# Layer-norm statistics of the second batch: last quarter moved from VectorE to ScalarE, with the wait counts around it

A Trainium2 kernel in raw Bass, reviewed for correctness before it was run.

## The reference

~~~python
import numpy as np
import jax
import jax.numpy as jnp
def _softmax(x, axis=-1):
    return jax.nn.softmax(x, axis=axis)
def _gelu(x):
    return jax.nn.gelu(x, approximate=True)
def _silu(x):
    return jax.nn.silu(x)
def _sigmoid(x):
    return jax.nn.sigmoid(x)
def _layernorm(x, axis=-1, eps=1e-05):
    m = jnp.mean(x, axis=axis, keepdims=True)
    v = jnp.var(x, axis=axis, keepdims=True)
    return (x - m) / jnp.sqrt(v + eps)
def _scatter_add(tgt, idx, src, axis=0):
    return tgt.at[idx].add(src)
def _segment_sum(src, seg, n):
    return jax.ops.segment_sum(src, seg, n)
kernel_name = 'mk_xattn_ffn_d1_seqx_r2_4f4bd9'
def setup_inputs(seed: int=0):
    np.random.seed(seed)
    _w = jnp.asarray
    def _rec_inputs():
        import jax
        import jax.numpy as jnp
        _rk = jax.random.key(seed)
        x = -0.000125 + 0.9999 * jax.random.normal(jax.random.fold_in(_rk, 1), (8, 512, 2048), jnp.float32)
        _lenS = 512 - jax.random.randint(jax.random.fold_in(_rk, 7), (8,), 0, max(1, 512 // 4) + 1, jnp.int32)
        _lenS2 = 512 - jax.random.randint(jax.random.fold_in(_rk, 8), (8,), 0, max(1, 512 // 4) + 1, jnp.int32)
        _ctx_4096P = jax.random.normal(jax.random.fold_in(_rk, 11), (8, 16, 2048), jnp.float32)
        _ctx_4096c = jax.random.dirichlet(jax.random.fold_in(_rk, 511), 0.3 * jnp.ones((16,), jnp.float32), (8, 512))
        _ctx_4096t = jnp.einsum('bsk,bkd->bsd', _ctx_4096c, _ctx_4096P)
        _ctx_4096t = _ctx_4096t * jax.lax.rsqrt(jnp.mean(jnp.square(_ctx_4096t)) + 1e-12) * 0.953939
        ctx_4096 = -1.52775e-05 + 0.999936 * (_ctx_4096t + 0.3 * jax.random.normal(jax.random.fold_in(_rk, 611), (8, 512, 2048), jnp.float32))
        return (x, ctx_4096)
    x, ctx_4096 = _rec_inputs()
    def _L0_xattn_setup():
        import jax, jax.numpy as jnp
        import numpy as np
        H = 8
        C = 2
        def _autocorrelation(Q, K, V):
            B, L, D = Q.shape
            d = D // H
            q = Q.reshape(B, L, H, d).transpose(0, 2, 1, 3)
            k = K.reshape(B, L, H, d).transpose(0, 2, 1, 3)
            v = V.reshape(B, L, H, d).transpose(0, 2, 1, 3)
            qf = jnp.fft.fft(q, axis=2)
            kf = jnp.fft.fft(k, axis=2)
            corr = jnp.fft.ifft(qf * jnp.conj(kf), axis=2).real
            topk = int(C * np.log(L))
            w, idx = jax.lax.top_k(corr.transpose(0, 1, 3, 2), topk)
            w = jax.nn.softmax(w, axis=-1)
            pos = jnp.arange(L)[:, None]
            out = jnp.zeros_like(v)
            for i in range(topk):
                g = jnp.minimum(idx[:, :, None, :, i] + pos, L - 1)
                out = out + w[:, :, None, :, i] * jnp.take_along_axis(v, g, axis=2)
            return out.transpose(0, 2, 1, 3).reshape(B, L, D)
        key = jax.random.key(seed)
        k1, k2, k3 = jax.random.split(key, 3)
        B, L, D = (16, 256, 2048)
        Q = jax.random.normal(k1, (B, L, D), dtype=jnp.float32)
        K = jax.random.normal(k2, (B, L, D), dtype=jnp.float32)
        V = jax.random.normal(k3, (B, L, D), dtype=jnp.float32)
        return {'Q': Q, 'K': K, 'V': V}
    _L0_xattn_all = _L0_xattn_setup()
    _L0_xattn_in = {k: v for k, v in _L0_xattn_all.items() if k in ()}
    del _L0_xattn_all
    def _L0_ffn_setup():
        import jax, jax.numpy as jnp
        import numpy as np
        IN_F = 2048
        OUT_F = 2048
        RANK = 8
        NUM_EXPERTS = 64
        TOP_K = 16
        ROUTER_DIM = 16
        ALPHA = 32
        SCALING = ALPHA / TOP_K
        BOTTLENECK = NUM_EXPERTS * RANK
        key = jax.random.key(seed)
        ks = jax.random.split(key, 5)
        x = jax.random.normal(ks[0], (4, 2048, IN_F), dtype=jnp.float32)
        bound_a = float(np.sqrt(6.0 / IN_F))
        A_w = jax.random.uniform(ks[1], (BOTTLENECK, IN_F), jnp.float32, -bound_a, bound_a)
        B_w = jax.random.normal(ks[2], (OUT_F, BOTTLENECK), dtype=jnp.float32) * 0.02
        Wq_w = jax.random.normal(ks[3], (ROUTER_DIM, IN_F), dtype=jnp.float32) * 0.02
        keys = jax.random.normal(ks[4], (NUM_EXPERTS, ROUTER_DIM), dtype=jnp.float32) * 0.01
        return {'x': x, 'A_w': A_w, 'B_w': B_w, 'Wq_w': Wq_w, 'keys': keys}
    _L0_ffn_all = _L0_ffn_setup()
    _L0_ffn_in = {k: v for k, v in _L0_ffn_all.items() if k in ('A_w', 'B_w', 'Wq_w', 'keys')}
    del _L0_ffn_all
    return {'x': x, 'ctx_4096': ctx_4096, 'L0_ffn_A_w': _L0_ffn_in['A_w'], 'L0_ffn_B_w': _L0_ffn_in['B_w'], 'L0_ffn_Wq_w': _L0_ffn_in['Wq_w'], 'L0_ffn_keys': _L0_ffn_in['keys']}
def reference(x, ctx_4096, L0_ffn_A_w, L0_ffn_B_w, L0_ffn_Wq_w, L0_ffn_keys):
    import jax
    import jax.numpy as jnp
    def _L0_xattn_ref(Q, K, V):
        import jax, jax.numpy as jnp
        import numpy as np
        H = 8
        C = 2
        def _autocorrelation(Q, K, V):
            B, L, D = Q.shape
            d = D // H
            q = Q.reshape(B, L, H, d).transpose(0, 2, 1, 3)
            k = K.reshape(B, L, H, d).transpose(0, 2, 1, 3)
            v = V.reshape(B, L, H, d).transpose(0, 2, 1, 3)
            qf = jnp.fft.fft(q, axis=2)
            kf = jnp.fft.fft(k, axis=2)
            corr = jnp.fft.ifft(qf * jnp.conj(kf), axis=2).real
            topk = int(C * np.log(L))
            w, idx = jax.lax.top_k(corr.transpose(0, 1, 3, 2), topk)
            w = jax.nn.softmax(w, axis=-1)
            pos = jnp.arange(L)[:, None]
            out = jnp.zeros_like(v)
            for i in range(topk):
                g = jnp.minimum(idx[:, :, None, :, i] + pos, L - 1)
                out = out + w[:, :, None, :, i] * jnp.take_along_axis(v, g, axis=2)
            return out.transpose(0, 2, 1, 3).reshape(B, L, D)
        return _autocorrelation(Q, K, V)
    def _L0_ffn_ref(x, A_w, B_w, Wq_w, keys):
        import jax, jax.numpy as jnp
        import numpy as np
        IN_F = 2048
        OUT_F = 2048
        RANK = 8
        NUM_EXPERTS = 64
        TOP_K = 16
        ROUTER_DIM = 16
        ALPHA = 32
        SCALING = ALPHA / TOP_K
        BOTTLENECK = NUM_EXPERTS * RANK
        q = jnp.einsum('bsd,rd->bsr', x, Wq_w)
        scores = jnp.einsum('bsr,er->bse', q, keys)
        top_vals, top_idx = jax.lax.top_k(scores, TOP_K)
        top_w = jax.nn.softmax(top_vals, axis=-1)
        gate = jnp.sum(jax.nn.one_hot(top_idx, NUM_EXPERTS, dtype=top_w.dtype) * top_w[..., None], axis=-2)
        z = jnp.einsum('bsd,nd->bsn', x, A_w)
        z = z.reshape(*z.shape[:-1], NUM_EXPERTS, RANK)
        z_gated = (z * gate[..., None]).reshape(*z.shape[:-2], BOTTLENECK)
        out = jnp.einsum('bsn,on->bso', z_gated, B_w) * SCALING
        return out
    x = x + _L0_xattn_ref(_layernorm(x, axis=-1), ctx_4096, ctx_4096)
    x = x + _L0_ffn_ref(_layernorm(x, axis=-1), L0_ffn_A_w, L0_ffn_B_w, L0_ffn_Wq_w, L0_ffn_keys)
    return x
_drawn_inputs = setup_inputs
def setup_inputs(seed=0):
    import zlib
    import numpy as np
    out = dict(_drawn_inputs(seed))
    spreads = {}
    factors = {}
    for name, (base, spread) in spreads.items():
        noise = np.random.default_rng([zlib.crc32(name.encode()), seed]).standard_normal(out[name].shape)
        drawn = base * np.exp(spread * noise) if base else spread * noise
        out[name] = jnp.asarray(drawn.astype(out[name].dtype))
    for name, factor in factors.items():
        out[name] = (out[name] * factor).astype(out[name].dtype)
    return out
~~~

## The kernel before

This version passed the check below.

Parts that the change does not touch are left out, as marked.

~~~python
from contextlib import ExitStack
import numpy as np
import concourse.bass as bass
from concourse import mybir
F32 = mybir.dt.float32
F32R = mybir.dt.float32r
ALU = mybir.AluOpType
ACT = mybir.ActivationFunctionType
B, L, D = 8, 512, 2048
P = 128
CH = 512
GPB = D // CH
GROUPS = B * GPB
LT = L // P
CT = CH // P
TOPK = 12
NEG = -3.0e38
EPS = 1e-5
NFFN, EXPERTS, RANK, RDIM, TOPE = 512, 64, 8, 16, 16
SCALING = 2.0
TOKENS = B * L
TT = TOKENS // P
KD = D // P
KN = NFFN // P
PARTS = 8
RING = 4
ROWS = np.concatenate([np.arange(P), 511 - np.arange(P), 255 - np.arange(P), 256 + np.arange(P)])
LAST_ROW = P
def transform_tables():
    H = L // 2
# ... lines 31 to 105 left out
def build_program(nc, x, ctx, a_w, b_w, wq_w, keys, tables, out):
    with ExitStack() as st:
        place = [st]
        def sb(name, shape, dt=F32):
            return place[0].enter_context(nc.sbuf_tensor(name, shape, dt))
        def under(name, shape):
            with nc.sbuf_tensor(name, shape, F32) as buf:
                return buf
        def ps(name, shape):
            return place[0].enter_context(nc.psum_tensor(name, shape, F32))
        def sem(name):
            return st.enter_context(nc.semaphore(name))
        ident, pace = sb("ident", [P, P]), sb("pace", [P, 32])
        sum_x, square_x = sb("sum_x", [P, LT, GPB]), sb("square_x", [P, LT, GPB])
        total_x, near_mean = sb("total_x", [P, 3, LT]), sb("near_mean", [P, LT])
        bn_x, norm_x = sb("bn_x", [P, LT, GPB, 6]), [sb(f"norm_x{n}", [P, LT, 2]) for n in range(2)]
        rstd2, shift2 = sb("rstd2", [P, TT]), sb("shift2", [P, TT])
        early = ExitStack()
        place[0] = early
        xfs, v_cyc, v_neg = [None, None], [None, None], [None, None]
        xfs[0], half_fold, stat_in = sb("xf0", [P, 4, CH]), sb("half_fold", [P, 4, CH]), sb("stat_in", [P, LT, CH])
        xfs[1], vf = sb("xf1", [P, 4, CH]), sb("vf", [P, 4, CH])
        fwd, v_last = sb("fwd", [P, 13, P]), sb("v_last", [P, CH])
        v_cyc[0], v_neg[0] = sb("v_cyc0", [P, 6, CH]), sb("v_neg0", [P, 6, CH])
        p_f, lags = sb("p_f", [P, 4, CH]), sb("lags", [P, L])
        sb("apart", [P, CH])
        e, pick = sb("e", [P, CT, L]), sb("pick", [P, CT, L])
        v_neg[1], v_cyc[1] = sb("v_neg1", [P, 6, CH]), sb("v_cyc1", [P, 6, CH])
        w_sb, w_cyc = sb("w_sb", [P, LT, CH]), sb("w_cyc", [P, 4, CH])
        wts = sb("wts", [P, 12, P])
        sb("apart2", [P, 20, P])
        prod = sb("prod", [P, 2, 4, CH])
        r_f, back = sb("r_f", [P, 8, CH]), sb("back", [P, 12, P])
        att_sb = sb("att_sb", [P, 4, CH])
        ones, rstd, shift = sb("ones", [P, 2]), sb("rstd", [P, LT]), sb("shift", [P, LT])
        consts = sb("consts", [P, 1 + 2 * LT])
        top, exp_top = sb("top", [P, CT, 16]), sb("exp_top", [P, CT, TOPK])
        neg_max, exp_sum, inv_sum = sb("neg_max", [P, CT]), sb("exp_sum", [P, CT]), sb("inv_sum", [P, CT])
        evac_ps = [ps(f"evac{s}", [P, CH]) for s in range(2)]
        lag_ps = [ps(f"lag{s}", [P, L]) for s in range(2)]
        pair_ps = ps("pair", [P, 4, CH])
        early.close()
        place[0] = st
# ... lines 149 to 161 left out
        zt_hi, zt_lo = sb("zt_hi", [P, KN, P], F32R), sb("zt_lo", [P, KN, P], F32R)
        b_in = under("b_in", [P, 4, KN, 512])
        b_lo, b_hi = sb("b_lo", [P, 4, KN, 512], F32R), sb("b_hi", [P, 4, KN, 512], F32R)
        tp_ps = [ps(f"tp{n}", [P, 4, P]) for n in range(2)]
        z_ps, sc_ps, zt_ps = ps("z", [P, NFFN]), ps("score_sums", [P, 512]), ps("zt", [P, KN, P])
        out_ps = [ps(f"out{n}", [P, 512]) for n in range(2)]
        tp_ps.append(ps("tp2", [P, 4, P]))
        tp_ps.append(zt_ps)
        start_loaded = [sem(f"start_loaded{n}") for n in range(GPB)]
        tables_loaded, fwd_loaded, x0_half = sem("tables_loaded"), sem("fwd_loaded"), sem("x0_half")
        stat_loaded, stat_used = sem("stat_loaded"), sem("stat_used")
        stat_summed, near_done, var_step = sem("stat_summed"), sem("near_done"), sem("var_step")
        norm_step, root_done, norm_ready = sem("norm_step"), sem("root_done"), sem("norm_ready")
        consts_set, squares_summed = sem("consts_set"), sem("squares_summed")
        x_loaded = [sem(f"x_loaded{n}") for n in range(2)]
        v_loaded, last_loaded, normed = sem("v_loaded"), sem("last_loaded"), sem("normed")
        v1_loaded = sem("v1_loaded")
        x_half, x_ready, v_half, v_ready = sem("x_half"), sem("x_ready"), sem("v_half"), sem("v_ready")
        evac_ready, evac_act, evac_dve, minus_done = sem("evac_ready"), sem("evac_act"), sem("evac_dve"), sem("minus_done")
        dc_scaled, dc_ready, dc_put = sem("dc_scaled"), sem("dc_ready"), sem("dc_put")
        w_copied, cyc_folded, edges_done = sem("w_copied"), sem("cyc_folded"), sem("edges_done")
        last_copied, z_part = sem("last_copied"), sem("z_part")
        pair_ready, prod_ready, add_done = sem("pair_ready"), sem("prod_ready"), sem("add_done")
        lag_ready, cos_copied, lag_folded, low_copied, corr_summed = (
            sem("lag_ready"), sem("cos_copied"), sem("lag_folded"), sem("low_copied"), sem("corr_summed"))
# ... lines 187 to 213 left out
        def quarter(r, off):
            return (3 + r + off) % GPB, (3 + r + off) // GPB
        def at_group(arr, k, r, off):
            q, later = quarter(r, off)
            return arr[bass.ds(k + later, 1), :, :, q * CH:(q + 1) * CH].rearrange("o p j c -> (o p) j c")
        def turned(l):
            return (pair_ps[:, 2, :], evac_ps[0][:], pair_ps[:, 3, :], evac_ps[1][:])[l]
# ... lines 221 to 248 left out
        W_BLOCKS = (2, 3, 0, 1)
        W_FOLDS = 12
        W_ORDER = (1, 0, 2, 3)
        LAST_ORDER = (1, 0, 3, 2)
        W_EDGES = 3
        CYC_FOLDS = 4
        def folded_of(g, t):
            return first_folded if g == GROUPS - 1 and t < 2 else w_folded
        NORM_OPS = 5
        NORM_STEPS = LT + 1
# ... lines 259 to 266 left out
        HALVES = (slice(0, D // 2), slice(D // 2, D))
# ... lines 268 to 295 left out
        def _(sp):
# ... lines 297 to 300 left out
            def load_last(k, r, off):
                q, later = quarter(r, off)
                row = ctx[bass.ds(k + later, 1), LAST_ROW:LAST_ROW + 1, q * CH:(q + 1) * CH].rearrange("o p c -> (o p) c")
                sp.dma_start(v_last[:], row.broadcast_to((P, CH))).then_inc(last_loaded, 16)
            def load_stat(k, r, dst, signal):
                sp.dma_start(dst, x_t[bass.ds(k + 2, 1), :, :, r * CH:(r + 1) * CH]
                             .rearrange("o p j c -> (o p) j c")).then_inc(signal, 16)
            for q, buf in enumerate((e[:], pick[:], p_f[:], r_f[:, 4:8, :])):
                load_stat(-2, q, buf, start_loaded[q])
                if q == 1:
# ... lines 311 to 313 left out
            load_last(-1, 1, 0)
            load_stat(-1, 0, stat_in[:], stat_loaded)
            sp.dma_start(att_sb[:], at_group(ctx_t, -1, 1, 1)).then_inc(v1_loaded, 16)
            sp.dma_start(lags[:], tables["lags"]).then_inc(tables_loaded, 16)
# ... lines 318 to 320 left out
            def body(k, r, a, b, f, s):
                i = 4 * k + 3 + r
                if is_step(i, 0):
                    sp.wait_ge(stat_used, LT * 2)
                    load_stat(-1, 1, stat_in[:], stat_loaded)
                if i + 2 < GROUPS:
                    sp.wait_ge(pair_ready, pair_x(i, 1) + 1)
                    load_x(k, r, 2)
                if is_step(i, 1):
                    sp.wait_ge(stat_loaded, 48)
                    load_stat(-1, 3, r_f[:, 0:4, :], stat_loaded)
                if f:
                    if not is_step(i, 1):
                        sp.wait_ge(evac_ready, evac_neg(i, 3) + 1)
                        load_v(k, r, 2 if is_step(i, 0) else 1)
                    sp.wait_ge(dc_scaled, i + 1)
                    sp.wait_ge(evac_dve, 2 * i + 2)
                    load_last(k, r, 1)
                for g in (2,) if is_step(i, 0) else (4,) if is_step(i, 1) else (i + 3,):
                    if g < GPB * (B - 1):
                        sp.wait_ge(stat_used, LT * (g + 1))
                        load_stat(g // GPB - 1, g % GPB, stat_in[:], stat_loaded)
                if is_step(i, GROUPS - 1):
                    last_group(i)
                if is_step(i, GROUPS):
                    last_step(i)
                    load_others(0, 2, 1)
                if b:
                    sp.wait_ge(att_done, i)
                    sp.dma_start(at_group(att_t, k, r, -1), att_sb[:]).then_inc(stored, 16)
            def load_part(n):
                sp.dma_start(part_of(n, a_in, b_in), a_w[n] if n < 4 else b_w[n - 4]).then_inc(part_loaded[n], 16)
            def load_rows(k, j, h):
# ... lines 354 to 358 left out
                    sp.wait_ge(c_added, 2 * t + h)
                sp.dma_start(cin[:], at_tile(out_halves, RING * k + partner(j))[:, HALVES[h]]).then_inc(cin_loaded, 16)
                if not (is_step(t, 0) and h == 0):
                    sp.wait_ge(x2_added, 2 * t + h)
                sp.dma_start(xin[:], at_tile(x_halves, t)[:, HALVES[h]]).then_inc(xin_loaded, 16)
            def store_half(u, r, h):
                sp.wait_ge(out_taken, out_at(u - 1, 2 * h + 1) + 1)
                to = at_tile(out_eighths, u - 1, 8) if h == 0 else at_tile(out_quarters, u - 1, 4)
                sp.dma_start(to[:, HALVES[h]], rows[r][:, HALVES[h]]).then_inc(out_stored, 16)
            def last_group(i):
                sp.wait_ge(stored, 16 * GPB)
                sp.wait_ge(pair_ready, pair_x(i - 1, 1) + 1)
                sp.wait_ge(stat_used, LT * (1 + GPB * (B - 1)))
                for h in range(2):
                    load_rows(0, 0, h)
                load_others(0, 0, 0)
                sp.wait_ge(v_ready, i + 1)
                for h in range(2):
                    load_rows(0, 1, h)
                sp.wait_ge(pair_ready, pair_x(i, 1) + 1)
                load_part(0)
                sp.wait_ge(evac_dve, 2 * i + 2)
                sp.wait_ge(dc_ready, i + 1)
                load_part(1)
                load_part(2)
# ... lines 384 to 426 left out
        def _(pe):
# ... lines 428 to 650 left out
            def tile_step(u, k, r, a, b, f):
# ... lines 652 to 668 left out
                if a:
# ... lines 670 to 673 left out
                    for kt in range(KD):
                        if (is_step(u, 0) or is_step(u, 1)) and kt % 4 == 0:
                            pe.wait_ge(tp_hi, tp_at(u, kt // 4) + 1)
                            pe.wait_ge(tp_lo, tp_at(u, kt // 4) + 1)
# ... lines 678 to 723 left out
        def _(dve):
            held = [0]
            def hold(sem_, value):
                dve.wait_ge(sem_, value)
                nc.vector.memset(pace[:, held[0] % 32:held[0] % 32 + 1], 0.0)
                held[0] += 1
            def statistics(src, q, n, tiles=range(LT)):
                for j in tiles:
                    op = nc.vector.bn_stats(bn_x[:, j, q, :], src[:, j, :])
                    if n is not None:
                        op.then_inc(stat_used, 1)
            def means(m):
                for j in range(LT):
                    nc.vector.bn_aggr(norm_x[0][:, j, :], bn_x[:, j, :, :].rearrange("p g s -> p (g s)")).then_inc(norm_step, 1)
            def later_sums(m):
                dve.wait_ge(stat_used, LT * (GPB * m + 1))
                dve.wait_ge(norm_ready, NORM_OPS * m)
                nc.vector.tensor_reduce(norm_x[0][:, :, 0], sum_x[:], mybir.AxisListType.X, ALU.add).then_inc(norm_step, 1)
                nc.vector.tensor_reduce(total_x[:, 0, :], square_x[:], mybir.AxisListType.X, ALU.add).then_inc(squares_summed, 1)
            def first_normalizers():
                mv, y = norm_x
                near, root = y[:, :, 0], y[:, :, 1]
                dve.wait_ge(consts_set, 3)
                dve.wait_ge(norm_step, NORM_STEPS)
                nc.vector.tensor_tensor(near, near, root, ALU.mult).then_inc(norm_ready, 1)
                dve.wait_ge(norm_ready, 1)
                nc.vector.tensor_tensor(near, near, root, ALU.mult).then_inc(norm_ready, 1)
                dve.wait_ge(norm_ready, 2)
# ... lines 752 to 762 left out
                nc.vector.tensor_tensor(xf[:, 0:2, :], half_fold[:, 0:4:2, :], half_fold[:, 1:4:2, :], ALU.add)
                nc.vector.tensor_tensor(xf[:, 2:4, :], half_fold[:, 0:4:2, :], half_fold[:, 1:4:2, :], ALU.subtract).then_inc(x_ready, 1)
            def invert(m):
                dve.wait_ge(root_done, 3 * m + 3)
                nc.vector.reciprocal(norm_x[1][:, :, 1], norm_x[1][:, :, 1]).then_inc(norm_step, 1)
            nc.vector.memset(pace[:], 0.0)
            for q, buf in enumerate((e[:], pick[:], p_f[:], r_f[:, 4:8, :])):
                dve.wait_ge(start_loaded[q], 16)
                statistics(buf, q, 0 if q == GPB - 1 else None)
            hold(stat_used, LT)
            means(0)
            invert(0)
            first_normalizers()
            first_fold()
            mean2, root2, near2 = norm_x[0][:, 0, :], norm_x[1][:, 0, 0:1], norm_x[1][:, 0, 1:2]
            bn_x2 = bn_x[:, 0, :, :]
            def part_low(n):
                dve.wait_ge(part_hi, n + 1)
                nc.vector.tensor_tensor(part_of(n, a_lo, b_lo), part_of(n, a_in, b_in), part_of(n, a_hi, b_hi).bitcast(F32),
                                        ALU.subtract).then_inc(part_lo, 1)
            def tile_low(t, q):
                dve.wait_ge(tp_hi, tp_at(t, q) + 1)
                part = slice(4 * q, 4 * q + 4)
                nc.vector.tensor_tensor(xt[:, 1, part, :], tp_ps[bank_of(t, q)][:], xt[:, 0, part, :].bitcast(F32),
                                        ALU.subtract).then_inc(tp_lo, 1)
# ... lines 788 to 791 left out
            def tile_mean(t):
                hold(stat2_step, 9 * t + 4)
                nc.vector.bn_aggr(mean2, bn_x2.rearrange("p g s -> p (g s)")).then_inc(stat2_step, 1)
                dve.wait_ge(stat2_step, 9 * t + 5)
                nc.vector.tensor_scalar(root2, mean2[:, 1:2], EPS, None, ALU.add).then_inc(stat2_step, 1)
# ... lines 797 to 809 left out
            def body(k, r, a, b, f, s):
                i = 4 * k + 3 + r
                cur, before = (r + 1) % 2, r % 2
                def products(idx, pair, vs, cos_plus=0.0, sin_plus=0.0):
                    c_ps, s_ps = (pair_ps[:, 2 * pair + part, :].unsqueeze(1).broadcast_to((P, 2, CH)) for part in range(2))
                    slot = prod[:, pair, :, :]
                    if not (isinstance(idx, int) and idx < 2):
# ... lines 817 to 867 left out
                def topk(t, stage):
                    if stage == 0:
                        hold(corr_summed, corr_at(i, t, 1))
                        op = nc.vector.max(top[:, t, 0:8], e[:, t, :])
                    elif stage == 1:
# ... lines 873 to 878 left out
                    elif stage == 3:
                        hold(topk_step[t], topk_at(i, 2))
                        op = nc.vector.max(top[:, t, 8:16], pick[:, t, :])
                    elif stage == 4:
                        dve.wait_ge(topk_step[t], topk_at(i, 3))
                        op = nc.vector.memset(top[:, t, TOPK:16], NEG)
                    else:
                        if t == 0:
                            dve.wait_ge(evac_act, 6 * i + 6)
                        hold(topk_step[t], topk_at(i, 4))
                        op = nc.vector.match_replace(left_in(t), top[:, t, 8:16], pick[:, t, :], NEG)
                    op.then_inc(topk_step[t], 1)
# ... lines 891 to 904 left out
                def choose_last():
                    topk_stages((2, 3), (4,))
                    if is_step(i, 0):
                        topk_stages((2, 3), (5,))
                        dve.wait_ge(stat_loaded, 48)
                        statistics(stat_in, 2, 2, (0,))
                        for t in (2, 3):
                            choose(t)
# ... lines 913 to 917 left out
                if is_step(i, 0):
                    dve.wait_ge(stat_loaded, 16)
                    statistics(stat_in, 0, 0)
                if a:
                    for n in range(2):
                        dve.wait_ge(pair_ready, pair_x(i, n) + 1)
                        dve.wait_ge(evac_act, 6 * i + 2 * n + 2)
                        dve.wait_ge(minus_done, 4 * i + n + 1)
                        products(prod_x(i, n), n, v_cyc[cur][:, 3 * n:3 * n + 3, :])
                        if n == 0 and not (is_step(i, 0) or is_step(i, 1)):
                            evac_sin(0)
                    if s and r == 3 and k + 2 == 1:
                        hold(stat_used, LT * (1 + GPB))
                        dve.wait_ge(norm_ready, NORM_OPS)
                        means(1)
                    if is_step(i, 0):
                        add_constant()
                        evac_sin(0)
                        dve.wait_ge(stat_loaded, 32)
                        statistics(stat_in, 1, 1)
                    else:
                        evac_sin(1)
                    if not (is_step(i, 0) or is_step(i, 1)):
                        add_constant()
                last_step = is_step(i, GROUPS)
# ... lines 943 to 950 left out
                            nc.vector.tensor_tensor(w_cyc[:, 2 * h + part, :], turned_last(2 * part), w_sb[:, 2 * part + 1, :], op).then_inc(cyc_folded, 1)
                    tile_mean(0)
                elif b:
                    dve.wait_ge(w_copied, LT * (i - 1) + 2)
                    for part in range(2):
                        if part == 1:
                            dve.wait_ge(w_copied, LT * i)
                        for h, op in enumerate((ALU.add, ALU.subtract)):
                            nc.vector.tensor_tensor(w_cyc[:, 2 * h + part, :], turned(2 * part), w_sb[:, 2 * part + 1, :], op).then_inc(cyc_folded, 1)
                if is_step(i, 1):
                    add_constant()
                    statistics(stat_in, 2, 2, (1, 2, 3))
                    dve.wait_ge(stat_loaded, 64)
                    statistics(r_f, 3, 3)
                woven = a and b and not is_step(i, 1)
                if is_step(i, 0):
                    sums_of((0, 1))
                elif woven:
                    sums_of((0, 1))
                if b:
                    for n in range(4):
                        blk = W_BLOCKS[n]
                        if last_step and n == 1:
                            tile_normalizer(0)
                        dve.wait_ge(pair_ready, pair_w(i, n) + 1)
                        if n == 0:
# ... lines 977 to 1144 left out
        def _(act):
            def norm(k, r, off, tiles, src=None):
                for j in tiles:
                    t = slice(j, j + 1)
                    part = xfs[(3 + r + off) % 2][:, j, :]
                    nc.scalar.activation(part, part if src is None else src[:, j, :], ACT.Identity, bias=shift[:, t], scale=rstd[:, t]).then_inc(normed, 1)
            def norm_inputs(k, r, off):
                g = 4 * k + 3 + r + off
                act.wait_ge(x_loaded[g % 2], 16 * (g // 2))
                act.wait_ge(norm_ready, NORM_OPS * (k + quarter(r, off)[1]) + NORM_OPS)
            def row_sums(g):
                act.wait_ge(stat_loaded, 16 * (g + 1))
                if g % GPB == 0:
                    act.wait_ge(norm_step, NORM_STEPS * (g // GPB) + LT)
                for j in range(LT):
                    nc.scalar.activation(stat_in[:, j, :], stat_in[:, j, :], ACT.Copy, scale=1.0 / D,
                                         accum_out=sum_x[:, j, g % GPB:g % GPB + 1]).then_inc(stat_summed, 1)
                if g % GPB == 0:
                    act.wait_ge(stat_summed, LT * (g + 1 - GPB))
                    nc.scalar.activation(near_mean[:], sum_x[:, :, 0], ACT.Copy, scale=-float(GPB)).then_inc(near_done, 1)
            def row_squares(g):
                act.wait_ge(stat_summed, LT * (g + 1 - GPB))
                act.wait_ge(near_done, g // GPB)
                for j in range(LT):
                    nc.scalar.activation(stat_in[:, j, :], stat_in[:, j, :], ACT.Square, bias=near_mean[:, j:j + 1], scale=float(D),
                                         accum_out=square_x[:, j, g % GPB:g % GPB + 1]).then_inc(stat_used, 1)
            def root(m):
                mv, y = norm_x
                act.wait_ge(norm_step, NORM_STEPS * m + LT)
                nc.scalar.activation(y[:, :, 0], mv[:, :, 1], ACT.Identity, bias=consts[:, 0:1], scale=-0.5).then_inc(root_done, 1)
                nc.scalar.activation(mv[:, :, 0], mv[:, :, 0], ACT.Copy, scale=-1.0).then_inc(root_done, 1)
                act.wait_ge(root_done, 3 * m + 1)
                nc.scalar.activation(y[:, :, 1], y[:, :, 0], ACT.Sqrt, scale=-2.0).then_inc(root_done, 1)
            def part_high(n):
                act.wait_ge(part_loaded[n], 16)
                nc.scalar.activation(part_of(n, a_hi, b_hi), part_of(n, a_in, b_in), ACT.Copy).then_inc(part_hi, 1)
            def tile_high(t, q):
                n = tp_at(t, q)
                act.wait_ge(tp_ready, n + 1)
                nc.scalar.activation(xt_full[:, q, :, :], tp_ps[bank_of(t, q)][:], ACT.Copy).then_inc(tp_full, 1)
                act.wait_ge(tp_full, n + 1)
                nc.scalar.activation(xt[:, 0, 4 * q:4 * q + 4, :], xt_full[:, q, :, :], ACT.Copy).then_inc(tp_hi, 1)
            def tile_root(t):
                act.wait_ge(stat2_step, 9 * t + 6)
                nc.scalar.activation(norm_x[1][:, 0, 1:2], norm_x[1][:, 0, 0:1], ACT.Sqrt).then_inc(root2_done, 1)
            def norm_tile(t, slot):
                act.wait_ge(norm2_ready, 2 * t + 2)
                col = bass.ds(t, 1)
                nc.scalar.activation(xn[:], rows[slot][:], ACT.Identity, bias=shift2[:, col],
                                     scale=rstd2[:, col]).then_inc(xn_ready, 1)
            act.wait_ge(consts_set, 3)
            nc.scalar.activation(inv_sum[:, 0:1], consts[:, 1:2], ACT.Sqrt)
# ... lines 1197 to 1199 left out
            def body(k, r, a, b, f, s):
                i = 4 * k + 3 + r
                cur, before = (r + 1) % 2, r % 2
                def evac_from(bank, n, dst):
                    act.wait_ge(evac_ready, n + 1)
                    nc.scalar.activation(dst, evac_ps[bank][:], ACT.Copy).then_inc(evac_act, 1)
                def minus(dst, src, n):
                    act.wait_ge(evac_act, n)
                    nc.scalar.activation(dst, src, ACT.Copy, scale=-1.0).then_inc(minus_done, 1)
                def copy_even():
                    act.wait_ge(pair_ready, pair_out(i, 0) + 1)
                    if not is_step(i, 1):
                        act.wait_ge(stored, 16 * (i - 1))
                    nc.scalar.activation(att_sb[:, 2:4, :], pair_ps[:, 0:2, :], ACT.Copy).then_inc(even_copied, 1)
                def weigh(g, t):
                    act.wait_ge(inv_done, CT * g + t + 1)
                    act.wait_ge(picked, CT * g + t + 1)
                    nc.scalar.activation(e[:, t, :], e[:, t, :], ACT.Copy, scale=inv_sum[:, t:t + 1]).then_inc(weighted, 1)
                def edges(g, tiles):
                    for t in tiles:
                        act.wait_ge(weighted, CT * g + t + 1)
                        first, second, third, fourth = (e[:, t, n * P:n * P + 1] for n in range(4))
                        nc.scalar.activation(third, third, ACT.Identity, bias=first, scale=-1.0).then_inc(edges_done, 1)
                        nc.scalar.activation(pick[:, t, P:P + 1], second, ACT.Identity, bias=fourth).then_inc(edges_done, 1)
                        nc.scalar.activation(pick[:, t, 3 * P:3 * P + 1], fourth, ACT.Identity, bias=second, scale=-1.0).then_inc(edges_done, 1)
                def lag_copies(tiles):
                    for t in tiles:
                        act.wait_ge(lag_ready, CT * i + t + 1)
                        nc.scalar.activation(e[:, t, 0:2 * P], lag_ps[t % 2][:, 0:2 * P], ACT.Copy).then_inc(cos_copied, 1)
                    for t in tiles:
                        act.wait_ge(lag_folded, corr_at(i, t, 1))
                        nc.scalar.activation(e[:, t, 2 * P:L].rearrange("p (h n) -> p h n", n=P),
                                             lag_ps[t % 2][:].rearrange("p (h s n) -> p h s n", s=2, n=P)[:, :, 1, :],
                                             ACT.Copy).then_inc(low_copied, 1)
                def big_exp(g, t):
                    act.wait_ge(topk_step[t], topk_at(g, 2))
                    nc.scalar.activation(e[:, t, :], e[:, t, :], ACT.Exp, bias=neg_max[:, t:t + 1]).then_inc(exp_done, 1)
                def top_exp(g, t):
                    act.wait_ge(topk_step[t], topk_at(g, 3))
                    nc.scalar.activation(exp_top[:, t, :], top[:, t, 0:TOPK], ACT.Exp, bias=neg_max[:, t:t + 1],
                                         accum_out=exp_sum[:, t:t + 1]).then_inc(exp_done, 1)
                if a:
                    if b and not is_step(i, 1):
# ... lines 1243 to 1272 left out
                if a:
# ... lines 1274 to 1278 left out
                    if not is_step(i, 0):
                        act.wait_ge(picked, CT * (i - 1) + 3)
                    nc.scalar.activation(lag_ps[0][0:1, :], v_last[0:1, :], ACT.Copy, scale=float(L)).then_inc(dc_scaled, 1)
                    minus(v_neg[cur][:, 2, :], v_neg[cur][:, 0, :], 6 * i + 5)
                    if is_step(i, 0):
                        lag_copies((0, 1))
                    evac_from(0, evac_neg(i, 2), v_neg[cur][:, 3, :])
                    minus(v_neg[cur][:, 5, :], v_neg[cur][:, 3, :], 6 * i + 6)
                if b:
                    for n, l in enumerate(W_ORDER) if not is_step(i, GROUPS) else ((0, 1), (2, 3)):
                        act.wait_ge(evac_ready, evac_wt(i, n) + 1)
                        nc.scalar.activation(w_sb[:, l, :], turned_last(l) if is_step(i, GROUPS) else turned(l), ACT.Copy).then_inc(w_copied, 1)
                if a and not is_step(i, 0):
                    lag_copies((0, 1))
                if s and r == 3:
                    root(k + 2)
                if i + 2 < GROUPS and r != 3:
                    norm_inputs(k, r, 2)
                    norm(k, r, 2, range(LT))
                if i > 1 and i + 2 < GPB * (B - 1):
                    row_sums(i + 2)
                    row_squares(i + 2)
                if i + 2 < GROUPS and r == 3:
                    norm_inputs(k, r, 2)
                    norm(k, r, 2, range(LT))
# ... lines 1304 to 1317 left out
                if b:
                    act.wait_ge(add_done, prod_w(i, 2) + 1)
                    act.wait_ge(dc_ready, i)
                    nc.scalar.activation(r_f[0:1, 0, :], v_cyc[before][0:1, 0, :], ACT.Copy).then_inc(dc_put, 1)
                if a:
                    big_exp(i, 1)
# ... lines 1324 to 1348 left out
            def tile_step(u, k, r, a, b, f):
                def copy_queries():
                    act.wait_ge(q_ready, 4 * u + 4)
                    if b:
                        act.wait_ge(sc_ready, u)
                    nc.scalar.activation(q_sb[:], sc_ps[:, 0:P], ACT.Copy).then_inc(q_copied, 1)
                def zt_high():
                    act.wait_ge(zt_ready, u)
                    if not is_step(u, 1):
                        act.wait_ge(out_ready, out_at(u - 2, 3) + 1)
                    nc.scalar.activation(zt_hi[:], zt_ps[:], ACT.Copy).then_inc(zt_hi_done, 1)
                def exponentials():
                    act.wait_ge(route_step, 5 * u + 3)
                    if b:
                        act.wait_ge(gate_ready, u)
                    nc.scalar.activation(score_exp[:], scores[:], ACT.Exp, bias=best_neg[:]).then_inc(gate_exp, 1)
                    act.wait_ge(route_step, 5 * u + 4)
                    nc.scalar.activation(best_exp[:], best[:], ACT.Exp, bias=best_neg[:], accum_out=gate_sum[:]).then_inc(gate_exp, 1)
                if a:
                    copy_queries()
                if is_step(u, 0):
# ... lines 1370 to 1372 left out
                    for q in range(4):
                        n = tp_at(1, q)
                        act.wait_ge(tp_ready, n + 1)
                        nc.scalar.activation(xt_full[:, q, :, :], tp_ps[q][:], ACT.Copy).then_inc(tp_full, 1)
                        if q < 3:
                            act.wait_ge(z_part, q + 1)
                        else:
                            act.wait_ge(z_ready, 1)
                        act.wait_ge(tp_full, n + 1)
                        nc.scalar.activation(xt[:, 0, 4 * q:4 * q + 4, :], xt_full[:, q, :, :], ACT.Copy).then_inc(tp_hi, 1)
                    exponentials()
                    part_high(4)
# ... lines 1385 to 1410 left out
        def _(pool):
# ... lines 1412 to 1454 left out
            def variance(m):
                mean, var = norm_x[0][:, :, 0], norm_x[0][:, :, 1]
                squares, off, off_square = (total_x[:, n, :] for n in range(3))
                done = 3 * (m - 2)
                pool.wait_ge(norm_step, NORM_STEPS * m + 1)
                nc.gpsimd.tensor_tensor(off, mean, near_mean[:], ALU.add).then_inc(var_step, 1)
                pool.wait_ge(squares_summed, m - 1)
# ... lines 1462 to 1464 left out
                pool.wait_ge(var_step, done + 3)
                nc.gpsimd.tensor_tensor(var, squares, off_square, ALU.subtract).then_inc(norm_step, LT - 1)
            def normalizers(m):
                mv, y = norm_x
                near, root = y[:, :, 0], y[:, :, 1]
                ready = NORM_OPS * m
                pool.wait_ge(norm_step, NORM_STEPS * (m + 1))
                nc.gpsimd.tensor_tensor(near, near, root, ALU.mult).then_inc(norm_ready, 1)
                pool.wait_ge(norm_ready, ready + 1)
# ... lines 1474 to 1501 left out
            nc.gpsimd.tensor_tensor(vf[:, 2:4, :], first[:, 0:4:2, :], first[:, 1:4:2, :], ALU.subtract).then_inc(v_ready, 1)
            second = r_f[:, 4:8, :]
            pool.wait_ge(x_ready, 1)
            pool.wait_ge(v1_loaded, 16)
            nc.gpsimd.tensor_tensor(second[:, 0:2, :], att_sb[:, 0:4:2, :], att_sb[:, 1:4:2, :], ALU.add)
            nc.gpsimd.tensor_tensor(second[:, 2:4, :], att_sb[:, 0:4:2, :], att_sb[:, 1:4:2, :], ALU.subtract).then_inc(v_half, 1)
            def body(k, r, a, b, f, s):
# ... lines 1509 to 1540 left out
                if is_step(i, GROUPS - 1):
                    add_half(0, 0, 0, 0)
                if f:
                    if b:
                        end_fold_x(i + 1)
                    if not is_step(i, 0):
                        begin_fold_v(i + 1)
                if b:
                    if not is_step(i, 1):
                        pool.wait_ge(pair_ready, pair_out(i - 1, 1) + 1)
                    for n in range(4):
                        blk = W_BLOCKS[n]
                        add_products(prod_w(i, n), n % 2, r_f[:, 2 * blk:2 * blk + 2, :])
                        if n == 0 and f:
                            middle_fold_v(i + 1)
                        if n == 2 and f:
                            third_fold_v(i + 1)
                        if n == 0 and s and r == 3:
                            pool.wait_ge(normed, LT * (i + 2))
                            normalizers(k + 2)
                if is_step(i, GROUPS - 1):
                    add_half(0, 0, 0, 1)
                if is_step(i, GROUPS):
                    add_half(1, 0, 1, 1)
                if f and not is_step(i, 0):
# ... lines 1566 to 1578 left out
_INS = ["x", "ctx_4096", "L0_ffn_A_w", "L0_ffn_B_w", "L0_ffn_Wq_w", "L0_ffn_keys"]
# ... lines 1580 to 1593 left out
def kernel(**inputs):
# ... lines 1595 to 1600 left out
    for name in _INS:
        a = _np.ascontiguousarray(laid_out(name, _np.asarray(inputs[name])))
        arrays[f"in_{name}_dram"] = a
        args.append(nc.dram_tensor(f"in_{name}_dram", a.shape, _mybir.dt.from_np(a.dtype), kind="ExternalInput").ap())
    for name, a in transform_tables().items():
        arrays[f"table_{name}_dram"] = a
        tabs[name] = nc.dram_tensor(f"table_{name}_dram", a.shape, _mybir.dt.float32, kind="ExternalInput").ap()
    out = nc.dram_tensor("out_0_dram", (B, L, D), _mybir.dt.float32, kind="ExternalOutput").ap()
# ... lines 1609 to 1612 left out
~~~

## The change

The change takes the statistics of the fourth channel quarter of batch 1 off VectorE, which is busy in step 1, and computes them on ScalarE. `last_quarter()` scales and sums each row to get the mean, then squares the centred rows and sums them. The results go straight into a `(count, mean, count*variance)` record in `bn_x`, whose count VectorE presets to 512, and `bn_aggr` then reads seven records instead of eight. The thresholds on `stat_used` drop by one quarter, and the next load into `stat_in` no longer waits for the fourth quarter.

~~~diff
--- before.py
+++ after.py
@@ -117,8 +117,9 @@
             return st.enter_context(nc.semaphore(name))
         ident, pace = sb("ident", [P, P]), sb("pace", [P, 32])
         sum_x, square_x = sb("sum_x", [P, LT, GPB]), sb("square_x", [P, LT, GPB])
         total_x, near_mean = sb("total_x", [P, 3, LT]), sb("near_mean", [P, LT])
+        minus_mean = sb("minus_mean", [P, LT])
         bn_x, norm_x = sb("bn_x", [P, LT, GPB, 6]), [sb(f"norm_x{n}", [P, LT, 2]) for n in range(2)]
         rstd2, shift2 = sb("rstd2", [P, TT]), sb("shift2", [P, TT])
         early = ExitStack()
         place[0] = early
@@ -170,8 +171,9 @@
         start_loaded = [sem(f"start_loaded{n}") for n in range(GPB)]
         tables_loaded, fwd_loaded, x0_half = sem("tables_loaded"), sem("fwd_loaded"), sem("x0_half")
         stat_loaded, stat_used = sem("stat_loaded"), sem("stat_used")
         stat_summed, near_done, var_step = sem("stat_summed"), sem("near_done"), sem("var_step")
+        count_set, quarter_meant, quarter_used = sem("count_set"), sem("quarter_meant"), sem("quarter_used")
         norm_step, root_done, norm_ready = sem("norm_step"), sem("root_done"), sem("norm_ready")
         consts_set, squares_summed = sem("consts_set"), sem("squares_summed")
         x_loaded = [sem(f"x_loaded{n}") for n in range(2)]
         v_loaded, last_loaded, normed = sem("v_loaded"), sem("last_loaded"), sem("normed")
@@ -337,9 +339,9 @@
                     sp.wait_ge(evac_dve, 2 * i + 2)
                     load_last(k, r, 1)
                 for g in (2,) if is_step(i, 0) else (4,) if is_step(i, 1) else (i + 3,):
                     if g < GPB * (B - 1):
-                        sp.wait_ge(stat_used, LT * (g + 1))
+                        sp.wait_ge(stat_used, LT * min(g + 1, GPB) if is_step(i, 0) or is_step(i, 1) else LT * g)
                         load_stat(g // GPB - 1, g % GPB, stat_in[:], stat_loaded)
                 if is_step(i, GROUPS - 1):
                     last_group(i)
                 if is_step(i, GROUPS):
@@ -367,9 +369,9 @@
                 sp.dma_start(to[:, HALVES[h]], rows[r][:, HALVES[h]]).then_inc(out_stored, 16)
             def last_group(i):
                 sp.wait_ge(stored, 16 * GPB)
                 sp.wait_ge(pair_ready, pair_x(i - 1, 1) + 1)
-                sp.wait_ge(stat_used, LT * (1 + GPB * (B - 1)))
+                sp.wait_ge(stat_used, LT * GPB * (B - 1))
                 for h in range(2):
                     load_rows(0, 0, h)
                 load_others(0, 0, 0)
                 sp.wait_ge(v_ready, i + 1)
@@ -732,12 +734,13 @@
                     op = nc.vector.bn_stats(bn_x[:, j, q, :], src[:, j, :])
                     if n is not None:
                         op.then_inc(stat_used, 1)
             def means(m):
+                records = 6 * GPB if m == 0 else 6 * GPB - 3
                 for j in range(LT):
-                    nc.vector.bn_aggr(norm_x[0][:, j, :], bn_x[:, j, :, :].rearrange("p g s -> p (g s)")).then_inc(norm_step, 1)
+                    nc.vector.bn_aggr(norm_x[0][:, j, :], bn_x[:, j, :, :].rearrange("p g s -> p (g s)")[:, 0:records]).then_inc(norm_step, 1)
             def later_sums(m):
-                dve.wait_ge(stat_used, LT * (GPB * m + 1))
+                dve.wait_ge(stat_used, LT * GPB * m)
                 dve.wait_ge(norm_ready, NORM_OPS * m)
                 nc.vector.tensor_reduce(norm_x[0][:, :, 0], sum_x[:], mybir.AxisListType.X, ALU.add).then_inc(norm_step, 1)
                 nc.vector.tensor_reduce(total_x[:, 0, :], square_x[:], mybir.AxisListType.X, ALU.add).then_inc(squares_summed, 1)
             def first_normalizers():
@@ -771,8 +774,9 @@
                 statistics(buf, q, 0 if q == GPB - 1 else None)
             hold(stat_used, LT)
             means(0)
             invert(0)
+            nc.vector.memset(bn_x[:, :, GPB - 1, 0:1], float(CH)).then_inc(count_set, 1)
             first_normalizers()
             first_fold()
             mean2, root2, near2 = norm_x[0][:, 0, :], norm_x[1][:, 0, 0:1], norm_x[1][:, 0, 1:2]
             bn_x2 = bn_x[:, 0, :, :]
@@ -926,9 +930,10 @@
                         products(prod_x(i, n), n, v_cyc[cur][:, 3 * n:3 * n + 3, :])
                         if n == 0 and not (is_step(i, 0) or is_step(i, 1)):
                             evac_sin(0)
                     if s and r == 3 and k + 2 == 1:
-                        hold(stat_used, LT * (1 + GPB))
+                        hold(quarter_used, LT)
+                        dve.wait_ge(stat_used, LT * GPB)
                         dve.wait_ge(norm_ready, NORM_OPS)
                         means(1)
                     if is_step(i, 0):
                         add_constant()
@@ -959,10 +964,8 @@
                             nc.vector.tensor_tensor(w_cyc[:, 2 * h + part, :], turned(2 * part), w_sb[:, 2 * part + 1, :], op).then_inc(cyc_folded, 1)
                 if is_step(i, 1):
                     add_constant()
                     statistics(stat_in, 2, 2, (1, 2, 3))
-                    dve.wait_ge(stat_loaded, 64)
-                    statistics(r_f, 3, 3)
                 woven = a and b and not is_step(i, 1)
                 if is_step(i, 0):
                     sums_of((0, 1))
                 elif woven:
@@ -1167,8 +1170,20 @@
                 act.wait_ge(near_done, g // GPB)
                 for j in range(LT):
                     nc.scalar.activation(stat_in[:, j, :], stat_in[:, j, :], ACT.Square, bias=near_mean[:, j:j + 1], scale=float(D),
                                          accum_out=square_x[:, j, g % GPB:g % GPB + 1]).then_inc(stat_used, 1)
+            def last_quarter():
+                act.wait_ge(count_set, 1)
+                act.wait_ge(stat_loaded, 64)
+                for j in range(LT):
+                    nc.scalar.activation(r_f[:, j, :], r_f[:, j, :], ACT.Copy, scale=1.0 / CH,
+                                         accum_out=bn_x[:, j, GPB - 1, 1:2]).then_inc(quarter_meant, 1)
+                act.wait_ge(quarter_meant, LT)
+                nc.scalar.activation(minus_mean[:], bn_x[:, :, GPB - 1, 1], ACT.Copy, scale=-1.0).then_inc(quarter_meant, 1)
+                act.wait_ge(quarter_meant, LT + 1)
+                for j in range(LT):
+                    nc.scalar.activation(r_f[:, j, :], r_f[:, j, :], ACT.Square, bias=minus_mean[:, j:j + 1], scale=float(CH),
+                                         accum_out=bn_x[:, j, GPB - 1, 2:3]).then_inc(quarter_used, 1)
             def root(m):
                 mv, y = norm_x
                 act.wait_ge(norm_step, NORM_STEPS * m + LT)
                 nc.scalar.activation(y[:, :, 0], mv[:, :, 1], ACT.Identity, bias=consts[:, 0:1], scale=-0.5).then_inc(root_done, 1)
@@ -1287,8 +1302,10 @@
                 if b:
                     for n, l in enumerate(W_ORDER) if not is_step(i, GROUPS) else ((0, 1), (2, 3)):
                         act.wait_ge(evac_ready, evac_wt(i, n) + 1)
                         nc.scalar.activation(w_sb[:, l, :], turned_last(l) if is_step(i, GROUPS) else turned(l), ACT.Copy).then_inc(w_copied, 1)
+                if is_step(i, 1):
+                    last_quarter()
                 if a and not is_step(i, 0):
                     lag_copies((0, 1))
                 if s and r == 3:
                     root(k + 2)
@@ -1549,8 +1566,10 @@
                     if not is_step(i, 1):
                         pool.wait_ge(pair_ready, pair_out(i - 1, 1) + 1)
                     for n in range(4):
                         blk = W_BLOCKS[n]
+                        if is_step(i, 1) and n == 2:
+                            pool.wait_ge(quarter_used, LT)
                         add_products(prod_w(i, n), n % 2, r_f[:, 2 * blk:2 * blk + 2, :])
                         if n == 0 and f:
                             middle_fold_v(i + 1)
                         if n == 2 and f:
~~~

## The check

The check is the build for the chip, then a run in the instruction-level simulator with its race detector on. The run must end, and the outputs must be finite and agree with the reference within bounds. The ways it can end:

A. it passes
B. a data race: two accesses to the same memory (SBUF, PSUM or DRAM) that nothing orders, a PSUM bank conflict among them
C. a semaphore race: a wait that different increments can meet, or an increment or clear that is not ordered with a wait and can change what the wait sees
D. deadlock or hang: instructions wait on each other for ever, whether the build finds the cycle, the simulator stops, or the run times out
E. NaN or inf turns up in an output or on the way
F. wrong values: finite, but they differ from the reference by more than the check allows
G. a read of memory that was never written or still holds another tile's data, or an access out of bounds
H. the build refuses the kernel: no space, an operand or instruction that the hardware rules do not allow, or a check of the builder such as low-precision accumulation
I. the chip stops the program with an error

## The review, before the run

**`stat_used` counts.** Batch 0 gives 4. Quarters g0, g1 and g2 of batch 1 bring it to 8, 12 and 16. The four increments of g3 are gone, so a later g ends at `LT*(g+1)`.
- Loading g2 at step 0 waits for `4*min(3,4)` = 12. Loading g4 at step 1 waits for `4*min(5,4)` = 16. Loading g5 at i=2 waits for 20. Each means the previous tenant of `stat_in` has been read.
- `later_sums` waits for 16m, and `last_group` waits for 112, the count after g27. Both agree.
- The first ScalarE increments, from `row_squares(4)`, come after `row_sums(4)` waits for `norm_step` 9. That needs `means(1)`, so they cannot meet VectorE's own wait for 16.

**`bn_x`.** The `memset` of the count follows `invert(0)`, whose `root_done` wait passes through ScalarE's wait on `norm_step` 4. The reads of `means(0)` are therefore finished.
- ScalarE waits for `count_set` before writing fields 1 and 2. VectorE holds on `quarter_used` 4 before `means(1)`, which also covers the count.
- The slice `[:, 0:21]` keeps fields 18 to 20 and drops the stale odd record. `tile_mean` later uses all 24 fields, after its own `bn_stats` writes.

**`r_f[:, 0:4, :]`.** The load of g3 fills it and ScalarE rewrites it in place. Pool then writes blocks 0 and 1 at n = 2 and 3 of `W_BLOCKS`. The new `pool.wait_ge(quarter_used, LT)` at n == 2 precedes both; n = 0 and 1 touch only slots 4 to 7.

**ScalarE chain.** `quarter_meant` 4 precedes the negation, and 5 precedes the squares. The arithmetic is `512*(x/512) - mean`, squared and summed, which is count times variance. Unequal counts of 256 and 512 rely on `bn_aggr` weighting its records; this is a small doubt.

**Deadlock.** Before `last_quarter`, ScalarE needs nothing that waits for `quarter_used`. SP issues g3 early in step 1. No cycle appears.

**`stat_loaded`, the place that deserves the least trust.** One semaphore serves all the loads g0, g1, g2 and so on, each adding 16. The design works only if two such loads are never in flight together.
- g1 and g2 are issued after `stat_used` shows that the earlier quarter was consumed, hence landed.
- g3 goes to another buffer and has no such wait, so SP has an explicit `sp.wait_ge(stat_loaded, 48)` before it.
- g4 was protected by its old wait for `stat_used` 20. That count included VectorE's `statistics(r_f, 3, 3)`, which ran after `dve.wait_ge(stat_loaded, 64)`.

The new wait for g4 is 16, which VectorE reaches with `statistics(stat_in, 2, 2, (1, 2, 3))`. That depends only on g2. The other SP waits between the two loads are `dc_scaled` 2 and `evac_dve` 4. ScalarE raises `dc_scaled` before it reaches `last_quarter`, and VectorE's evacuations do not read g3 either. SP can therefore issue g4 with g3 still in flight.

Both transfers add to `stat_loaded` from 48. ScalarE's `act.wait_ge(stat_loaded, 64)` could be met by 10 increments of g3 and 6 of g4. It would then read an `r_f` that has not fully landed. The Trainium skill's page on DMA states this case: completions from a later transfer can fill the count of an earlier one, and the same queue does not order them.

Even if g3 lands first in the simulated timing, no edge orders g4's increments after ScalarE's wait for 64. The rest of the kernel separates such loads: `start_loaded[q]`, `x_loaded[2]`, and `v1_loaded` beside `v_loaded`. An SP wait for `stat_loaded` 64 before g4, or a separate semaphore for g3, would close it.

**Space.** One [128, 4] tile and three semaphores are added; a refusal is unlikely.

Chances: A 8%, B 5%, C 78%, D 2%, E 1%, F 3%, G 1%, H 2%, I 0%.

Forecast: C

## The result

The version failed with a semaphore race.

~~~text
SemaphoreRace: SP (I-85) increments semaphore 107:stat_loaded from 64 to 80 and is not ordered after Activation (I-12362)'s wait for it >= 64, which can be met by SP (I-80) (incremented it to 64) and also by this update: on hardware the wait may pass after either.
~~~

## The repair

A later version passed the same check. Against the failing version:

~~~diff
--- before.py
+++ after.py
@@ -334,19 +334,21 @@
                 if f:
                     if not is_step(i, 1):
                         sp.wait_ge(evac_ready, evac_neg(i, 3) + 1)
                         load_v(k, r, 2 if is_step(i, 0) else 1)
                     sp.wait_ge(dc_scaled, i + 1)
                     sp.wait_ge(evac_dve, 2 * i + 2)
                     load_last(k, r, 1)
                 for g in (2,) if is_step(i, 0) else (4,) if is_step(i, 1) else (i + 3,):
                     if g < GPB * (B - 1):
-                        sp.wait_ge(stat_used, LT * min(g + 1, GPB) if is_step(i, 0) or is_step(i, 1) else LT * g)
+                        sp.wait_ge(stat_used, LT * 3 if is_step(i, 0) else LT * g)
+                        if is_step(i, 1):
+                            sp.wait_ge(quarter_used, LT)
                         load_stat(g // GPB - 1, g % GPB, stat_in[:], stat_loaded)
                 if is_step(i, GROUPS - 1):
                     last_group(i)
                 if is_step(i, GROUPS):
                     last_step(i)
                     load_others(0, 2, 1)
                 if b:
                     sp.wait_ge(att_done, i)
                     sp.dma_start(at_group(att_t, k, r, -1), att_sb[:]).then_inc(stored, 16)
~~~

## Why

`stat_loaded` is shared by all the quarter loads of the later batches, each adding 16. Counted from the code, g0 brings it to 16, g1 to 32 and g2 to 48. In step 1 SP issues g3 into `r_f` (`load_stat(-1, 3, r_f[:, 0:4, :], stat_loaded)`), which brings it to 64, and then g4 into `stat_in`, which brings it to 80. These are the two updates in the message: I-80 takes the semaphore to 64 and I-85 from 64 to 80. The waiter is `act.wait_ge(stat_loaded, 64)` in `last_quarter()`.

In the old version g4 waited for `LT * (g + 1)` = 20 on `stat_used`. The last four of those 20 came from `statistics(r_f, 3, 3)`, which VectorE ran after `dve.wait_ge(stat_loaded, 64)`. The count of 20 therefore meant that the only shown consumer had already passed its wait for 64.

The change deletes those two VectorE lines and moves the consumer to ScalarE, which reports on `quarter_used`. The threshold for g4 becomes `LT * min(g + 1, GPB)` = 16. VectorE reaches 16 with `statistics(stat_in, 2, 2, (1, 2, 3))`, which concerns g2 only. That proves that `stat_in` is free, but says nothing about g3 or about ScalarE's wait.

The other links stop short of it too. `dc_scaled` precedes `last_quarter()` on ScalarE. VectorE's folds before the g2 statistics wait for `w_copied`, which ScalarE raises in the block just before `last_quarter()`. In the lines shown, SP can be ordered up to that block and no further. So g4 may add to the semaphore while ScalarE still waits for 64. For example, 48 plus 10 from g3 plus 6 from g4 is 64.

The old threshold could not simply stay. After the change, 20 is first reached by `row_squares(4)`, which needs g4 to be loaded.

The repair that counts is `sp.wait_ge(quarter_used, LT)` under `if is_step(i, 1):`, before the load of g4. In the code shown, only the Square activations of `last_quarter()` raise `quarter_used`, and they follow ScalarE's wait for 64 in program order. When SP sees 4, that wait has passed and g3 has fully landed and been read. This cures the fault: g4's increments now come after ScalarE's wait for 64, and the two transfers are no longer in flight together.

The rewritten line `LT * 3 if is_step(i, 0) else LT * g` changes no number. Step 0 still waits for 12, step 1 for 16, and later steps for `LT * g`. It has nothing to do with the failure. The ScalarE arithmetic, the `bn_x` record, the 21-field slice and Pool's `quarter_used` wait are unchanged in the passing version.

A separate semaphore for g3, with the later `stat_loaded` thresholds in `row_sums` lowered by 16, should also remove the fault (not run). An SP wait for `stat_loaded` 64 would make g3 land before g4 starts, but would not order g4 after ScalarE's wait. Whether the checker accepts that is not settled. Nor does the evidence show whether the wait would pass early in practice. In the reported run I-80 completed the count first.

## On a chip

It could do harm on a chip: ScalarE could pass its wait for 64 on a mix of increments from g3 and g4, read parts of `r_f` that have not landed, and give batch 1 a wrong mean and variance. This rests on the Trainium skill's page "DMA: Bandwidth & Descriptors", which says that two DMAs in flight on one semaphore can fill each other's count and reports stale reads on trn2. How often this kernel's timing would hit it is not shown.

## The review in hindsight

The review named the fault and the right letter. The deciding step was to ask what the old value of 20 had carried besides the freedom of `stat_in`: "That count included VectorE's `statistics(r_f, 3, 3)`, which ran after `dve.wait_ge(stat_loaded, 64)`." It then showed that 16 "depends only on g2", and checked the other SP waits between the two loads.

The review says that an SP wait for `stat_loaded` 64 before g4 "would close it". That wait keeps the increments from mixing. An SP wait on the same semaphore does not order g4 after ScalarE's wait, but SP has then itself first waited for the counted loads, as it does with `sp.wait_ge(stat_loaded, 48)` before g3. The repair waits on a signal that the consumer raises after its own wait, which is the safer form.

The review could also have named `w_copied`, the latest ScalarE point among the shown links that bound g4, which lies directly before `last_quarter()`.

## What to carry to other kernels

When a consumer moves to another engine and gets its own semaphore, list everything the old counter proved to every waiter, including facts about other buffers, before lowering a threshold. For a semaphore shared by several DMAs, check for each wait that the next DMA on it is issued only after that wait has passed, ideally through a signal the waiter raises afterwards, or that its issuer has itself first waited for the counted loads, as SP does with `sp.wait_ge(stat_loaded, 48)` before g3. A wait that proves the destination buffer free does not by itself prove that the previous transfer on the same semaphore was awaited, when that transfer went to another buffer.
